# A change to a kernel

A Trainium2 kernel in Tile for eight cores. Each change is traced through the code before it is run; then its result is given, and at the end why.

## The inputs

From the reference program:

~~~python
kernel_name = 'mk_seq_postln_d1_jaxref_r8_557d6e'
~~~

The reference program's inputs, by name, type and shape, before any split over the cores:

~~~text
L0_attn_x: bfloat16 [8, 512, 128]
L0_attn_Wq: bfloat16 [128, 128]
L0_attn_Wk: bfloat16 [128, 64]
L0_attn_Wv: bfloat16 [128, 64]
L0_attn_Wo: bfloat16 [128, 128]
L0_attn_lambda_q1: bfloat16 [4]
L0_attn_lambda_k1: bfloat16 [4]
L0_attn_lambda_q2: bfloat16 [4]
L0_attn_lambda_k2: bfloat16 [4]
L0_attn_rms_w: bfloat16 [8]
L0_ffn_router_w: bfloat16 [128, 8]
L0_ffn_router_b: bfloat16 [8]
L0_ffn_w1: bfloat16 [8, 128, 1024]
L0_ffn_w2: bfloat16 [8, 512, 128]
~~~

## The kernel

This version passes the check below.

~~~python
import math
import numpy as np
import concourse.bass as bass
import concourse.tile as tile
from concourse import mybir
from concourse.kernels.custom_comms.mesh import tile_mesh_allgather_device
F32 = mybir.dt.float32
F16 = mybir.dt.float16
BF16 = mybir.dt.bfloat16
ALU = mybir.AluOpType
ACT = mybir.ActivationFunctionType
AX = mybir.AxisListType
T = 512
E = 128
LAMBDA_INIT = 0.8 - 0.6 * math.exp(-0.3 * 12)
RMS_EPS = 1e-6
LN_EPS = 1e-5
def input_shard_spec():
    return {"L0_attn_x": (("core_a", "core_b", "hbm"), None, None)}
def rope_tables():
    inv = 1.0 / 10000.0 ** (np.arange(0, 4, 2, dtype=np.float32) / 4)
    fr = np.outer(np.arange(T, dtype=np.float32), inv)
    c, s = np.cos(fr).astype(np.float32), np.sin(fr).astype(np.float32)
    ct = np.stack([c[:, 0], c[:, 1], c[:, 0], c[:, 1]])
    st = np.stack([s[:, 0], s[:, 1], -s[:, 0], -s[:, 1]])
    return np.ascontiguousarray(ct), np.ascontiguousarray(st)
I32 = mybir.dt.int32
MAGIC = float(0x5F3759DF)
def row_mask():
    p = np.arange(128)
    return ((p[:, None] % 32) // 4 == np.arange(8)[None, :]).astype(np.float32)
def quad_mask():
    p = np.arange(128) // 4
    return (p[:, None] == p[None, :]).astype(np.float32)
SAFE_SCORE = 10.9
class K:
    pass
def rsqrt_ops(k, out, x, n, tag):
    V, wp = k.V, k.wp
    y = wp.tile([128, n], F32, name="rq_y_" + tag)
    t = wp.tile([128, n], F32, name="rq_t_" + tag)
    V.tensor_scalar(out=t[:].bitcast(I32), in0=x.bitcast(I32), scalar1=1, scalar2=None, op0=ALU.logical_shift_right)
    yield
    V.tensor_scalar(out=y[:].bitcast(I32), in0=t[:].bitcast(I32), scalar1=-1.0, scalar2=MAGIC, op0=ALU.mult, op1=ALU.add)
    yield
    for it in range(2):
        V.scalar_tensor_tensor(out=t[:], in0=y[:], scalar=-0.5, in1=y[:], op0=ALU.mult, op1=ALU.mult)
        yield
        V.tensor_tensor(out=t[:], in0=t[:], in1=x, op=ALU.mult)
        yield
        V.scalar_tensor_tensor(out=out if it else y[:], in0=t[:], scalar=1.5, in1=y[:], op0=ALU.add, op1=ALU.mult)
        yield
def run(ops):
    for _ in ops:
        pass
def weave(*gens):
    gens = list(gens)
    while gens:
        for g in list(gens):
            if next(g, gens) is gens:
                gens.remove(g)
def kernel(tc, ins, outs):
    nc = tc.nc
    out = outs[0]
    with (
        tc.sbuf_pool(name="const", bufs=1) as cp,
        tc.sbuf_pool(name="work", bufs=2) as wp,
        tc.sbuf_pool(name="pt", bufs=8) as pp,
    ):
        k = K()
        k.V, k.S, k.G, k.PE = V, S, G, PE = nc.vector, nc.scalar, nc.gpsimd, nc.tensor
        k.cp, k.wp, k.nc = cp, wp, nc
        k.ins, k.out = ins, out
        load(tc, k, ins)
        k.x1 = cp.tile([128, 4, E], F32, name="x1")
        k.x1b = cp.tile([128, 4, E], BF16, name="x1b")
        k.ei = cp.tile([128, 4], F32, name="ei")
        k.es = cp.tile([128, 4], F32, name="es")
        k.oh3 = cp.tile([128, 8], F32, name="oh3")
        k.x1Tb = cp.tile([128, 128], BF16, name="x1Tb")
        k.lt = cp.tile([128, 3, 8], BF16, name="lt")
        k.ohb = cp.tile([128, 4, 8], BF16, name="ohb")
        k.ob = cp.tile([128, 4, E], BF16, name="ob")
        with tc.psum_pool(name="ps1", bufs=1) as ps1:
            with tc.psum_pool(name="scores", bufs=3) as k.scores:
                with tc.manual_schedule(engines={mybir.EngineType.PE, mybir.EngineType.DVE, mybir.EngineType.Activation}):
                    permute_weights(k)
                    project(tc, k, ps1)
                moe_constants(k)
                k.moe = Sparse(k, ps1)
                attention(tc, k, ps1, pp)
            with tc.psum_pool(name="banks", bufs=1) as k.banks:
                experts(tc, k)
            gather_out(tc, k)
def load(tc, k, ins):
    nc, cp, V, S, G = k.nc, k.cp, k.V, k.S, k.G
    ct, st = rope_tables()
    tab_d = nc.inline_tensor(np.ascontiguousarray(np.stack([ct, st], 1)), name="rope_tab")
    rm_d = nc.inline_tensor(row_mask().astype(np.float16), name="row_mask")
    S.preload_act_table(ACT.Exp)
    k.xt = xt = cp.tile([128, 4, E], BF16, name="xt")
    wq = cp.tile([128, 128], BF16, name="wq")
    wk = cp.tile([128, 64], BF16, name="wk")
    k.wv = wv = cp.tile([128, 64], BF16, name="wv")
    wo = cp.tile([128, 128], BF16, name="wo")
    k.tab = cp.tile([128, 2, T], F32, name="tab")
    k.rmask = cp.tile([128, 8], F16, name="rmask")
    x_v = ins["L0_attn_x"][0].rearrange("(j p) e -> p j e", p=128)
    nc.sync.dma_start(out=xt[:], in_=x_v)
    nc.scalar.dma_start(out=wk[:], in_=ins["L0_attn_Wk"][:, :])
    nc.scalar.dma_start(out=wq[:], in_=ins["L0_attn_Wq"][:, :])
    for lo, hi in ((0, 128), (128, 512)):
        nc.sync.dma_start(out=k.tab[:, :, lo:hi], in_=bass.AP(tab_d, lo, [[0, 32], [2 * T, 4], [T, 2], [1, hi - lo]]))
    nc.scalar.dma_start(out=k.rmask[:], in_=rm_d[:, :])
    nc.scalar.dma_start(out=wv[:], in_=ins["L0_attn_Wv"][:, :])
    nc.scalar.dma_start(out=wo[:], in_=ins["L0_attn_Wo"][:, :])
    k.idb = cp.tile([128, 128], BF16, name="idb")
    k.idf = cp.tile([128, 128], F32, name="idf")
    for t in (k.idb, k.idf):
        G.memset(t[:], 1.0)
        G.affine_select(out=t[:], in_=t[:], compare_op=ALU.is_equal, fill=0.0, base=0,
                        pattern=[[1, 128]], channel_multiplier=-1)
    k.id16 = cp.tile([128, 128], F16, name="id16")
    k.mhalf = cp.tile([128, 4], F32, name="mhalf")
    G.memset(k.mhalf[:], -0.5)
    k.iota8 = cp.tile([128, 8], F32, name="iota8")
    G.iota(k.iota8[:], pattern=[[1, 8]], base=0, channel_multiplier=0, allow_small_or_imprecise_dtypes=True)
    rw = cp.tile([128, 8], BF16, name="rw")
    k.rb = cp.tile([128, 8], BF16, name="rb")
    rms = cp.tile([128, 1], BF16, name="rms")
    lam = cp.tile([128, 4, 4], BF16, name="lam")
    for i, n in enumerate(("q1", "k1", "q2", "k2")):
        nc.sync.dma_start(out=lam[:, i, :], in_=bass.AP(ins["L0_attn_lambda_" + n], 0, [[0, 128], [1, 4]]))
    nc.sync.dma_start(out=rms[:], in_=bass.AP(ins["L0_attn_rms_w"], 0, [[0, 16], [1, 8], [1, 1]]))
    nc.sync.dma_start(out=rw[:], in_=ins["L0_ffn_router_w"][:, :])
    nc.sync.dma_start(out=k.rb[:], in_=bass.AP(ins["L0_ffn_router_b"], 0, [[0, 128], [1, 8]]))
    k.quad = cp.tile([128, 128], F16, name="quad")
    nc.sync.dma_start(out=k.quad[:], in_=nc.inline_tensor(quad_mask().astype(np.float16), name="quad_mask")[:, :])
    k.wq, k.wk = wq, wk
    k.w1 = w1 = cp.tile([128, 8, 1024], BF16, name="w1")
    k.w2 = w2 = cp.tile([128, 8, 4, 128], BF16, name="w2")
    for e in range(0, 8, 2):
        nc.sync.dma_start(out=w1[:, e:e + 2, :], in_=ins["L0_ffn_w1"][e:e + 2].rearrange("e p f -> p e f"))
    for e in range(0, 8, 4):
        nc.sync.dma_start(out=w2[:, e:e + 4], in_=ins["L0_ffn_w2"][e:e + 4].rearrange("e (k p) d -> p e k d", p=128))
    k.late = lam, wo, rms, rw
def permute_weights(k):
    cp, V, S, wq, wk = k.cp, k.V, k.S, k.wq, k.wk
    k.wqp = wqp = cp.tile([128, 2, 128], BF16, name="wqp")
    k.wkp = wkp = cp.tile([128, 2, 128], BF16, name="wkp")
    wq_v = wq[:].rearrange("p (a r1 rep i d) -> p r1 i a rep d", a=4, r1=2, rep=2, i=2)
    wk_v = wk[:].rearrange("p (a r1 i d) -> p r1 i a d", a=4, r1=2, i=2)
    for r1 in range(2):
        for dst, v, eng in ((wkp, wk_v, V.tensor_copy), (wqp, wq_v, S.copy)):
            d = dst[:, :, 64 * r1:64 * r1 + 64].rearrange("p v (i a rep d) -> p v i a rep d", i=2, a=4, rep=2)
            src = v[:, r1].unsqueeze(3).broadcast_to([128, 2, 4, 2, 4]) if dst is wkp else v[:, r1]
            eng(out=d[:, 0], in_=src)
            eng(out=d[:, 1, :, :, :, 0:2], in_=src[:, :, :, :, 2:4])
            eng(out=d[:, 1, :, :, :, 2:4], in_=src[:, :, :, :, 0:2])
def project(tc, k, ps):
    cp, wp, V, S, G, PE = k.cp, k.wp, k.V, k.S, k.G, k.PE
    xT = cp.tile([128, T], BF16, name="xT")
    kq = cp.tile([128, 2, T], F16, name="kq")
    k.qc = kq[:, 1, :]
    k.kq = kq
    k.ksm = cp.tile([128, 8, T], F16, name="ksm")
    k.vext = cp.tile([128, 4, 8, 9], F16, name="vext")
    G.memset(k.vext[:], 1.0)
    xtp = ps.tile([128, T], BF16, name="mm")
    for j in range(4):
        PE.transpose(xtp[:, 128 * j:128 * j + 128], k.xt[:, j, :], k.idb[:])
    V.tensor_copy(out=xT[:, 0:128], in_=xtp[:, 0:128])
    V.tensor_copy(out=xT[:, 128:512], in_=xtp[:, 128:512])
    for pi in range(4):
        piece(k, ps, xT, kq, pi)
        if pi == 0:
            vp = ps.tile([128, 4, 64], F32, name="pv")
            for j in range(4):
                PE.matmul(vp[:, j, :], lhsT=xT[:, 128 * j:128 * j + 128], rhs=k.wv[:], start=True, stop=True)
            S.copy(out=k.vext[:, :, :, 0:8], in_=vp[:].rearrange("p j (g d) -> p j g d", g=8))
    late_constants(k)
def late_constants(k):
    cp, V, G, S = k.cp, k.V, k.G, k.S
    lam, wo, rms, rw = k.late
    lp = cp.tile([128, 2, 4], F32, name="lp")
    lsum = cp.tile([128, 2], F32, name="lsum")
    k.nlam = cp.tile([128, 1], F32, name="nlam")
    lv = lam[:].rearrange("p (m w) d -> p m w d", m=2)
    V.tensor_tensor(out=lp[:], in0=lv[:, :, 0, :], in1=lv[:, :, 1, :], op=ALU.mult)
    V.tensor_reduce(out=lsum[:], in_=lp[:], axis=AX.X, op=ALU.add)
    k.lsum = lsum
    k.wof = cp.tile([128, 128], F32, name="wof")
    V.tensor_scalar(out=k.wof[:], in0=wo[:], scalar1=rms[:, 0:1], scalar2=None, op0=ALU.mult)
    V.tensor_scalar(out=k.wof[:], in0=k.wof[:], scalar1=1.0 - LAMBDA_INIT, scalar2=None, op0=ALU.mult)
    k.rwf = cp.tile([128, 8], F32, name="rwf")
    V.tensor_copy(out=k.rwf[:], in_=rw[:])
    V.tensor_copy(out=k.id16[:], in_=k.idb[:])
def lambda_ops(k):
    lexp = k.cp.tile([128, 2], F32, name="lexp")
    return [
        ("A", 0.0, lambda: k.S.activation(out=lexp[:], in_=k.lsum[:], func=ACT.Exp)),
        ("D", 0.0, lambda: k.V.scalar_tensor_tensor(out=k.nlam[:], in0=lexp[:, 1:2], scalar=-LAMBDA_INIT, in1=lexp[:, 0:1], op0=ALU.add, op1=ALU.subtract)),
    ]
def piece(k, ps, xT, kq, pi):
    wp, V, G, PE = k.wp, k.V, k.G, k.PE
    n = 128
    lo, hi = n * pi, n * pi + n
    pr = ps.tile([128, 2, 2, 128], F32, name="pv" if pi % 2 else "mm")
    for u, wt in enumerate((k.wkp, k.wqp)):
        for v in range(2):
            PE.matmul(pr[:, u, v, :], lhsT=wt[:, v, :], rhs=xT[:, lo:hi], start=True, stop=True)
    m = wp.tile([128, 2, 2, 128], F32, name="m")
    V.tensor_tensor(out=m[:], in0=pr[:], in1=k.tab[:, :, lo:hi].unsqueeze(1).broadcast_to([128, 2, 2, n]), op=ALU.mult)
    V.tensor_tensor(out=kq[:, :, lo:hi], in0=m[:, :, 0, :], in1=m[:, :, 1, :], op=ALU.add)
    for j0, eng in ((0, V), (4, V if pi < 2 else G)):
        eng.tensor_tensor(out=k.ksm[:, j0:j0 + 4, lo:hi], in0=kq[:, 0, lo:hi].unsqueeze(1).broadcast_to([128, 4, n]),
                          in1=k.rmask[:, j0:j0 + 4].unsqueeze(2).broadcast_to([128, 4, n]), op=ALU.mult)
def attention(tc, k, ps1, pp):
    V, S, G, PE = k.V, k.S, k.G, k.PE
    work = []
    for tb in range(4):
        chunks = []
        for rr in (0, 2):
            dg = [(j, tb) for j in range(8)]
            of = [(j, sb) for j in range(8) for sb in range(tb)]
            chunks.append([[bl[4 * i:4 * i + 4] for i in range(len(bl) // 4)] for bl in (dg, of)])
        diag = [((rr, bk), (rr + 1, bk)) for bi in range(2) for rr in (0, 2) for bk in [chunks[rr // 2][0][bi]]]
        off = [((rr, bk), (rr + 1, bk)) for bi in range(2 * tb) for rr in (0, 2) for bk in [chunks[rr // 2][1][bi]]]
        order = []
        for i in range(4):
            order.append(diag[i])
            order += off[i:i + 1]
        order += off[4:]
        n = len(order)
        work += [(tb, c, n, ch) for c, ch in enumerate(order)]
    pvs = {}
    scs, pts = {}, {}
    active = []
    def qk(i):
        tb, c, n, ch = work[i]
        sc = scs[i] = k.scores.tile([128, 2, 512], F32, name="sc")
        for u in range(4):
            for half, (r, bl) in enumerate(ch):
                j, sb = bl[u]
                PE.matmul(sc[:, half, 128 * u:128 * u + 128],
                          lhsT=k.ksm[32 * r:32 * r + 32, j, 128 * sb:128 * sb + 128],
                          rhs=k.qc[32 * r:32 * r + 32, 128 * tb:128 * tb + 128], start=True, stop=True)
    def ex(i):
        tb, c, n, ch = work[i]
        pt = pts[i] = pp.tile([128, 2, 512], F16, name="pt")
        S.activation(out=pt[:], in_=scs[i][:], func=ACT.Exp, scale=0.5)
        if ch[0][1][0][1] == tb:
            G.affine_select(out=pt[:], in_=pt[:], compare_op=ALU.is_ge, fill=0.0, base=0,
                            pattern=[[0, 8], [1, 128]], channel_multiplier=-1)
    def is_diag(i):
        tb, c, n, ch = work[i]
        return ch[0][1][0][1] == tb
    def lag(i):
        tb, c = work[i][:2]
        return (3 if is_diag(i) else 2) + (tb > 0 and c < 2)
    done = {}
    def pvm(i):
        tb, c, n, ch = work[i]
        if tb not in pvs:
            pvs[tb] = ps1.tile([128, 512], F32, name="pv")
            done[tb] = 0
        pv = pvs[tb]
        for half, (r, bl) in enumerate(ch):
            for u in range(4):
                j, sb = bl[u]
                a, rep, r1, ii = j // 2, j % 2, r // 2, r % 2
                g = 2 * a + r1
                m = (2 * g + rep) * 2 + ii
                PE.matmul(pv[:, 9 * m:9 * m + 9], lhsT=pts[i][:, half, 128 * u:128 * u + 128],
                          rhs=k.vext[:, sb, g, :], start=(done[tb] == 0),
                          stop=(done[tb] == 8 * n - 1), skip_group_check=True)
                done[tb] += 1
        if done[tb] == 8 * n:
            ops = block_ops(tc, k, ps1, tb, pv)
            if tb < 3:
                active.append([0, post(ops)])
            else:
                k.last_ops = [o for o in ops if not isinstance(o, int)]
    def steps():
        for it in list(active):
            if it[0] > 0:
                it[0] -= 1
                continue
            w = next(it[1], None)
            if w is None:
                active.remove(it)
            else:
                it[0] = w - 1
    N = len(work)
    queue = []
    active.append([4, post(lambda_ops(k))])
    active.append([7, post(guard_ops(tc, k, ps1))])
    with tc.manual_schedule(engines={mybir.EngineType.PE, mybir.EngineType.Activation}):
        qk(0)
        qk(1)
        for i in range(N + 2):
            if i < N:
                ex(i)
                queue.append(i)
            if i + 2 < N:
                qk(i + 2)
            for q in list(queue):
                if i - q >= lag(q):
                    queue.remove(q)
                    pvm(q)
            if i < N:
                steps()
        for it in active:
            run(it[1])
    with tc.If(k.safe < 128, preferred_fallthrough_block=True):
        shifted_attention(tc, k, ps1, pvs[3])
def experts(tc, k):
    with tc.manual_schedule(engines={mybir.EngineType.PE, mybir.EngineType.Activation, mybir.EngineType.DVE, mybir.EngineType.Pool}):
        silu_table = k.cp.tile([128, 1], F32, name="silu_table")
        k.S.activation(out=silu_table[:], in_=k.exl2[:, 0:1], func=ACT.Silu)
        tail(k)
def guard_ops(tc, k, ps1):
    V, PE, wp = k.V, k.PE, k.wp
    n2 = wp.tile([128, 2], F32, name="n2", bufs=1)
    sq = wp.tile([128, 2, T], F16, name="nsq", bufs=1)
    ok = wp.tile([128, 1], F16, name="okf", bufs=1)
    oki = k.cp.tile([128, 1], I32, name="oki")
    t = {}
    def norms():
        n = k.scores.tile([128, 2, 512], F32, name="sc")
        for u in range(2):
            PE.matmul(n[:, u, :], lhsT=k.quad[:], rhs=sq[:, u, :], start=True, stop=True)
        V.tensor_reduce(out=n2[:], in_=n[:], axis=AX.X, op=ALU.max)
    def count():
        t["n"] = ps1.tile([128, 512], F32, name="mm")
        PE.matmul(t["n"][:, 0:1], lhsT=k.ones16[:], rhs=ok[:], start=True, stop=True)
        V.tensor_copy(out=oki[:], in_=t["n"][:, 0:1])
    def load_flag():
        with tc.block():
            k.safe = k.nc.values_load(oki[0:1, 0:1])
    def op(fn):
        return ("D", 0.0, fn)
    return [
        op(lambda: V.tensor_tensor(out=sq[:], in0=k.kq[:], in1=k.kq[:], op=ALU.mult)), 2,
        op(norms),
        op(lambda: V.tensor_tensor(out=n2[:, 0:1], in0=n2[:, 0:1], in1=n2[:, 1:2], op=ALU.mult)),
        op(lambda: V.tensor_scalar(out=ok[:], in0=n2[:, 0:1], scalar1=4.0 * SAFE_SCORE ** 2, scalar2=None, op0=ALU.is_le)), 3,
        op(count), 6,
        op(load_flag),
    ]
def shifted_attention(tc, k, ps1, pv3):
    V, S, G, PE, wp = k.V, k.S, k.G, k.PE, k.wp
    pvx = wp.tile([128, 4, 288], F32, name="pvx", bufs=1)
    mask = wp.tile([128, 4, T], F32, name="fmask", bufs=1)
    G.memset(mask[:], 0.0)
    G.affine_select(out=mask[:], in_=mask[:], compare_op=ALU.is_ge, fill=-3e38, base=0, pattern=[[128, 4], [-1, T]], channel_multiplier=1)
    qm = wp.tile([128, 4, T], F16, name="fqm", bufs=1)
    G.memset(qm[:], 0.0)
    for r in range(4):
        G.tensor_copy(out=qm[32 * r:32 * r + 32, r, :], in_=k.qc[32 * r:32 * r + 32, :])
    with tc.For_i(0, 4) as tb, tc.For_i(0, 4) as a, tc.For_i(0, 2) as rep:
        for r in range(4):
            sc = k.scores.tile([128, 2, 512], F32, name="sc")
            PE.matmul(sc[:, 0, :], lhsT=qm[:, r, bass.ds(tb * 128, 128)],
                      rhs=k.ksm[:, bass.ds(a * 2 + rep, 1), :].rearrange("p j t -> p (j t)"), start=True, stop=True)
            s = wp.tile([128, T], F32, name="fs")
            V.scalar_tensor_tensor(out=s[:], in0=sc[:, 0, :], scalar=0.5, in1=mask[:, bass.ds(tb, 1), :].rearrange("p j t -> p (j t)"), op0=ALU.mult, op1=ALU.add)
            mx = wp.tile([128, 1], F32, name="fmx")
            V.tensor_reduce(out=mx[:], in_=s[:], axis=AX.X, op=ALU.max)
            V.tensor_scalar(out=s[:], in0=s[:], scalar1=mx[:, 0:1], scalar2=None, op0=ALU.subtract)
            p = wp.tile([128, T], F16, name="fp")
            S.activation(out=p[:], in_=s[:], func=ACT.Exp)
            pT = ps1.tile([128, T], F16, name="mm")
            for b in range(4):
                PE.transpose(pT[:, 128 * b:128 * b + 128], p[:, 128 * b:128 * b + 128], k.id16[:])
            pt = wp.tile([128, T], F16, name="fpt")
            V.tensor_copy(out=pt[:], in_=pT[:])
            for b in range(4):
                PE.matmul(sc[:, 1, 0:9], lhsT=pt[:, 128 * b:128 * b + 128],
                          rhs=k.vext[:, b, bass.ds(a * 2 + r // 2, 1), :].rearrange("p g d -> p (g d)"), start=(b == 0), stop=(b == 3))
            V.tensor_copy(out=pvx[:, bass.ds(tb, 1), bass.ds((a * 8 + rep * 2 + (4 * (r // 2) + r % 2)) * 9, 9)], in_=sc[:, 1, 0:9])
    for tb in range(3):
        run(post(block_ops(tc, k, ps1, tb, pvx[:, tb, :])))
    V.tensor_copy(out=pv3[:, 0:288], in_=pvx[:, 3, :])
class Plan:
    def __init__(self):
        self.nodes = []
    def add(self, eng, dur, fn, deps=(), more=0.0, take=None, give=None, key=None):
        self.nodes.append(dict(eng=eng, dur=dur, fn=fn, deps=list(deps), more=more, key=key, take=take, give=give, start=None, end=None))
        return len(self.nodes) - 1
    def issue(self, room, begin):
        rest = [0.0] * len(self.nodes)
        for i in reversed(range(len(self.nodes))):
            n = self.nodes[i]
            rest[i] = max(rest[i] + n["dur"], n["dur"] + n["more"])
            for d in n["deps"]:
                assert d < i
                rest[d] = max(rest[d], rest[i] + (0.2 if self.nodes[d]["eng"] != n["eng"] else 0.13 if n["eng"] in "DG" else 0.06))
        for n, r in zip(self.nodes, rest):
            n["rank"] = -r - LEAD.get(n["key"], 0.0)
        free = dict(begin)
        left = list(range(len(self.nodes)))
        ret = {r: [] for r in room}
        order = []
        while left:
            cand = {}
            for i in left:
                n = self.nodes[i]
                if any(self.nodes[d]["end"] is None for d in n["deps"]):
                    continue
                st = free[n["eng"]]
                for d in n["deps"]:
                    dn = self.nodes[d]
                    st = max(st, dn["end"] + (0.2 if dn["eng"] != n["eng"] else 0.13 if n["eng"] in "DG" else 0.06))
                if n["take"] and room[n["take"]] == 0:
                    if not ret[n["take"]]:
                        continue
                    st = max(st, min(ret[n["take"]]) + 0.2)
                cand.setdefault(n["eng"], []).append((st, n["rank"], i))
            picks = []
            for eng, c in cand.items():
                first = min(c)[0]
                rank, st, i = min((rank, st, i) for st, rank, i in c if st <= first + SLACK[eng])
                fill = [(r, s, j) for s, r, j in c if s + max(self.nodes[j]["dur"], 0.07) <= st + 0.04 and s < st]
                picks.append(min(fill) if fill else (rank, st, i))
            _, st, i = min(picks, key=lambda p: (p[1], p[0], p[2]))
            n = self.nodes[i]
            left.remove(i)
            n["start"], n["end"] = st, st + n["dur"]
            free[n["eng"]] = st + max(n["dur"], 0.07)
            if n["take"]:
                if room[n["take"]]:
                    room[n["take"]] -= 1
                else:
                    ret[n["take"]].remove(min(ret[n["take"]]))
            if n["give"]:
                ret[n["give"]].append(n["end"])
            order.append(i)
        for i in sorted(order, key=lambda i: (self.nodes[i]["start"], order.index(i))):
            self.nodes[i]["fn"]()
        return max(n["end"] for n in self.nodes)
SLACK = {"P": 0.3, "A": 0.3, "D": 0.25, "G": 0.3, "S": 0.0}
def tail(k):
    pl, moe = Plan(), k.moe
    V, S, G = k.V, k.S, k.G
    dn = Dense(k, moe.ps1)
    add = pl.add
    prev = ()
    x1t = oh = None
    for o in k.last_ops:
        prev = (add(*o, deps=prev, key="O" if x1t else "X"),)
        if o[0] == "A" and x1t is None:
            x1t = prev
    oh = prev
    prev = ()
    for o in prob_ops(k, 2, k.exl2):
        prev = (add(*o, deps=prev, key="E"),)
    es2 = (add("G", 0.25, lambda: G.tensor_copy(out=moe.esb[:], in_=k.es[:, 0:NB]), deps=prev),)
    low = add("G", 0.9, moe.low_part)
    names = {"count": add("P", 0.25, moe.count, key="R")}
    for name, dur, after, _, fn in moe.rank_ops():
        names[name] = add("D", dur, fn, deps=[names[a] for a in after], key="R")
    w1o = add("S", 6.4, lambda: None, deps=(names["load"],))
    w2o = add("S", 3.7, lambda: None, deps=(w1o,))
    prev = (names["slots"],)
    perms = [add("D", 0.36, lambda tb=tb: moe.permute(tb), deps=prev, key="R") for tb in range(NB)]
    g0 = add("P", 1.28, lambda: moe.gather(0), key="G", deps=perms, take="bank")
    g1 = add("P", 0.8, lambda: moe.gather(1), key="G1", deps=perms, take="bank")
    xs0 = add("A", 0.48, lambda: moe.gathered(0), key="G", deps=(g0,), give="bank")
    xs1 = add("A", 0.32, lambda: moe.gathered(1), key="G1", deps=(g1,))
    sb = add("P", 1.0, moe.slot_prob, key="B", deps=(g1,) + es2)
    sbc = add("D", 0.14, moe.slot_prob_copy, key="B", deps=(sb, xs1), give="bank")
    dg = add("A", 0.95, moe.diag, key="T", deps=prev)
    sp = add("P", 0.32, moe.slots_row, key="T", deps=(dg, g1), take="bank")
    sl = add("A", 0.37, moe.slots_copy, key="T", deps=(sp,), give="bank")
    pts = [add("G" if b < POOL_PT else "D", 1.22 if b < POOL_PT else 0.23, lambda b=b: moe.transposed(b), deps=(sl,), key="T2") for b in range(7)]
    def unit(src, args, deps, n, pe, how, key):
        ua = add("P", pe / 2, lambda: src.up(*args, 0), deps=deps, take="bank", key=key)
        ug = add("P", pe / 2, lambda: src.up(*args, 1), deps=(ua,), take="bank", key=key)
        a = add("A", 0.05 + n / 1200, lambda: src.act(*args), deps=(ua,), give="bank", key=key)
        if how == "D":
            return add("D", 0.07 + n / 960, lambda: src.mul(*args, how), deps=(a, ug), give="bank", key=key)
        c = add("A", 0.05 + n / 1200, lambda: src.gcopy(*args), deps=(ug,), give="bank", key=key)
        return add("G" if how == "P" else "D", 1.15 * n / 512 if how == "P" else 0.07 + n / 1920, lambda: src.mul(*args, how), deps=(a, c), key=key)
    lo_us = [unit(moe, (f, 0, 512), (xs0,), 512, 0.43, how, "L%d" % f) for f, how in zip(range(4), LO)]
    hi_us = [unit(moe, (f, 512, NSLOT), (xs1, w1o), 320, 0.32, how, "H%d" % f) for f, how in zip(range(4), HI)]
    d0 = add("P", 0.65, lambda: moe.down(0, 4, 0), key="Y", deps=lo_us, take="pv")
    d1 = add("P", 0.65, lambda: moe.down(4, 8, 0), key="Y", deps=lo_us + [d0])
    y0 = add("A", 0.66, lambda: moe.down_copy(0, 8, 0), key="Y", deps=(d0, d1, sbc), give="pv")
    d2 = add("P", 0.9, lambda: moe.down(0, NOV, 512), key="Y2", deps=hi_us + [y0, w2o], take="bank")
    y1 = add("A", 0.48, lambda: moe.down_copy(0, NOV, 512), key="Y2", deps=(d2,), give="bank")
    zr = add("P", 1.19, moe.residual, key="Z", deps=(y0, low), take="pv")
    zb = add("P", 0.8, lambda: moe.unsort(0, 4), key="Z1", deps=(zr, y0, *pts[0:4]))
    z = add("P", 0.6, lambda: moe.unsort(4, 7), key="Z2", deps=(zb, y1, *pts[4:7]))
    prev = (z,)
    for eng, dur, fn, give in moe.finish_ops():
        prev = (add(eng, dur, fn, deps=prev, more=A_AHEAD, give=give, key="F"),)
    last = d = None
    for e, how in zip(range(8), LAST):
        u = unit(dn, (e,), x1t, 512, 0.53, how, "D%d" % e)
        d = add("P", 0.3, lambda e=e: dn.down(e), key="D%d" % e, deps=(u,) + oh + ((d,) if e else ()), take="y")
        deps = (d,) + oh + ((last,) if last is not None else ())
        last = add("D", 0.263, lambda e=e: dn.acc_add(e), key="C", deps=deps, more=1.9, give="y")
    pl.issue(dict(bank=5, pv=1, y=2), dict(P=0.7, A=0.5, D=0.7, G=0.0, S=0.0))
    dn.finish()
def gather_out(tc, k):
    nc = k.nc
    parts = [(lo, hi, k.cp.tile([128, 8, (hi - lo) * 128], BF16, name="every%d" % lo)) for lo, hi in ((0, 3), (3, 4))]
    with tc.collective(replica_groups=[list(range(8))], shared_outs=[every[:] for _, _, every in parts], sems=2) as cc:
        for (lo, hi, every), sem in zip(parts, cc.sems):
            cc.remote_dma_broadcast_einops(every[:], k.ob[:, lo:hi].rearrange("p j e -> p (j e)"), remote_sem=sem, repeat="R p f -> S p R f")
            cc.wait_inc(sem, 16, acquire=[every[:]])
    for lo, hi, every in parts:
        for b in range(0, 8, 4):
            if hi - lo == 1:
                (nc.scalar if b else nc.sync).dma_start(out=k.out[b:b + 4, 128 * lo:128 * hi, :].rearrange("b p e -> p b e"), in_=every[:, b:b + 4, :])
            else:
                for c in range(b, b + 4):
                    nc.sync.dma_start(out=k.out[c, 128 * lo:128 * hi, :].rearrange("(p j) e -> p (j e)", p=128), in_=every[:, c, :])
def block_ops(tc, k, ps1, tb, pv):
    wp, V, S, G, PE = k.wp, k.V, k.S, k.G, k.PE
    ops, t = [], {}
    def op(eng, dur, fn):
        ops.append((eng, dur, fn))
    def new(name, shape, dtype=F32):
        t[name] = wp.tile(shape, dtype, name=name)
        return t[name]
    pvv = pv[:, 0:288].rearrange("p (m c) -> p m c", c=9)
    op("D", 0.265, lambda: V.reciprocal(out=new("rl", [128, 32])[:], in_=pvv[:, :, 8]))
    op("D", 0.335, lambda: V.tensor_tensor(out=new("am", [128, 32, 8])[:], in0=pvv[:, :, 0:8], in1=t["rl"][:].unsqueeze(2).broadcast_to([128, 32, 8]), op=ALU.mult))
    def amv(i):
        return t["am"][:].rearrange("p (h i) d -> p h i d", i=2)[:, :, i, :]
    op("D", 0.263, lambda: V.scalar_tensor_tensor(out=new("at", [128, 16, 8])[:], in0=amv(1), scalar=k.nlam[:, 0:1], in1=amv(0), op0=ALU.mult, op1=ALU.add))
    op("D", 0.202, lambda: V.tensor_tensor(out=new("sq", [128, 16, 8])[:], in0=t["at"][:], in1=t["at"][:], op=ALU.mult))
    op("D", 0.202, lambda: V.tensor_reduce(out=new("ss", [128, 16])[:], in_=t["sq"][:], axis=AX.X, op=ALU.add))
    op("D", 0.077, lambda: V.tensor_scalar(out=t["ss"][:], in0=t["ss"][:], scalar1=0.125, scalar2=RMS_EPS, op0=ALU.mult, op1=ALU.add))
    def rsqrt_list(dst, src, n, tag):
        box = []
        def start():
            box.append(rsqrt_ops(k, dst(), src(), n, tag))
            next(box[0])
        op("D", 0.08, start)
        for _ in range(7):
            op("D", 0.08, lambda: next(box[0], None))
    rsqrt_list(lambda: new("rs", [128, 16])[:], lambda: t["ss"][:], 16, "rms")
    op("D", 0.202, lambda: V.tensor_tensor(out=new("an", [128, 16, 8])[:], in0=t["at"][:], in1=t["rs"][:].unsqueeze(2).broadcast_to([128, 16, 8]), op=ALU.mult))
    ops.append(6)
    def mm():
        t["ms"] = ps1.tile([128, 512], F32, name="mm")
        return t["ms"]
    op("P", 0.213, lambda: PE.transpose(mm()[:, 0:128], t["an"][:].rearrange("p h d -> p (h d)"), k.idf[:]))
    op("D", 0.2, lambda: V.tensor_copy(out=new("anT", [128, 128])[:], in_=t["ms"][:, 0:128]))
    ops.append(2)
    op("P", 0.426, lambda: PE.matmul(mm()[:, 0:128], lhsT=t["anT"][:], rhs=k.wof[:], start=True, stop=True))
    op("D", 0.2, lambda: V.tensor_tensor(out=new("h", [128, 128])[:], in0=t["ms"][:, 0:128], in1=k.xt[:, tb, :], op=ALU.add))
    x1 = k.x1[:, tb, :]
    op("D", 0.2, lambda: V.bn_stats(out=new("st6a", [128, V.BN_STATS_DIM])[:], in_=t["h"][:]))
    op("D", 0.075, lambda: V.bn_aggr(out=new("mva", [128, 2])[:], in_=t["st6a"][:]))
    new_rs = lambda: new("rsa", [128, 1])[:]
    if tb == 3:
        op("G", 0.175, lambda: G.tensor_scalar(out=new_rs(), in0=t["mva"][:, 1:2], scalar1=LN_EPS, scalar2=None, op0=ALU.add))
        op("G", 0.505, lambda: G.tensor_tensor(out=t["rsa"][:], in0=t["rsa"][:], in1=k.mhalf[:, 0:1], op=ALU.pow))
    else:
        op("D", 0.07, lambda: V.tensor_scalar(out=new("vea", [128, 1])[:], in0=t["mva"][:, 1:2], scalar1=LN_EPS, scalar2=None, op0=ALU.add))
        rsqrt_list(new_rs, lambda: t["vea"][:], 1, "lna")
    op("D", 0.256, lambda: V.tensor_scalar(out=x1, in0=t["h"][:], scalar1=t["mva"][:, 0:1], scalar2=t["rsa"][:, 0:1], op0=ALU.subtract, op1=ALU.mult))
    ops.append(4 if tb == 2 else 5)
    op("P", 0.213, lambda: PE.transpose(mm()[:, 0:128], x1, k.idf[:]))
    op("D", 0.2, lambda: V.tensor_copy(out=new("x1T", [128, 128])[:], in_=t["ms"][:, 0:128]))
    if tb < 3:
        op("D", 0.135, lambda: V.tensor_copy(out=k.x1b[:, tb, :], in_=x1))
    else:
        op("A", 0.16, lambda: S.copy(out=k.x1Tb[:], in_=t["ms"][:, 0:128]))
    ops.append(2)
    op("P", 0.1, lambda: PE.matmul(mm()[:, 0:8], lhsT=t["x1T"][:], rhs=k.rwf[:], start=True, stop=True))
    op("D", 0.077, lambda: V.tensor_tensor(out=new("lg", [128, 8])[:], in0=t["ms"][:, 0:8], in1=k.rb[:], op=ALU.add))
    op("D", 0.15, lambda: V.max_with_indices(out_max=new("mx", [128, 8])[:], out_indices=new("mi", [128, 8], mybir.dt.uint32)[:], in_=t["lg"][:]))
    ei = k.ei[:, tb:tb + 1]
    op("D", 0.07, lambda: V.tensor_copy(out=ei, in_=t["mi"][:, 0:1]))
    if tb < 3:
        op("D", 0.133, lambda: V.tensor_scalar(out=k.ohb[:, tb, :], in0=k.iota8[:], scalar1=ei, scalar2=None, op0=ALU.is_equal))
        op("D", 0.133, lambda: V.tensor_scalar(out=k.lt[:, tb, :], in0=k.iota8[:], scalar1=ei, scalar2=None, op0=ALU.is_lt))
    exl = k.exl2 if tb == 2 else wp.tile([128, 8], F32, name="exl")
    op("D", 0.133, lambda: V.tensor_scalar(out=exl[:], in0=t["lg"][:], scalar1=t["mx"][:, 0:1], scalar2=None, op0=ALU.subtract))
    if tb == 2:
        return ops
    ops.append(2)
    return ops + prob_ops(k, tb, exl)
def prob_ops(k, tb, exl):
    wp, V, S = k.wp, k.V, k.S
    ops, t = [], {"exl": exl}
    def op(eng, dur, fn):
        ops.append((eng, dur, fn))
    def new(name, shape, dtype=F32):
        t[name] = wp.tile(shape, dtype, name=name)
        return t[name]
    es = k.es[:, tb:tb + 1]
    if tb < 2:
        op("A", 0.1, lambda: S.activation(out=t["exl"][:], in_=t["exl"][:], func=ACT.Exp))
    else:
        op("A", 0.1, lambda: S.activation(out=new("rth", [128, 8])[:], in_=t["exl"][:], func=ACT.Tanh, scale=0.5))
        op("D", 0.073, lambda: V.tensor_scalar(out=new("rdn", [128, 8])[:], in0=t["rth"][:], scalar1=-1.0, scalar2=1.0, op0=ALU.mult, op1=ALU.add))
        op("D", 0.119, lambda: V.reciprocal(out=t["rdn"][:], in_=t["rdn"][:]))
        op("D", 0.077, lambda: V.scalar_tensor_tensor(out=t["exl"][:], in0=t["rth"][:], scalar=1.0, in1=t["rdn"][:], op0=ALU.add, op1=ALU.mult))
    op("D", 0.077, lambda: V.tensor_reduce(out=es, in_=t["exl"][:], axis=AX.X, op=ALU.add))
    op("D", 0.075, lambda: V.reciprocal(out=es, in_=es))
    if tb == 3:
        op("D", 0.194, lambda: V.tensor_scalar(out=k.oh3[:], in0=k.iota8[:], scalar1=k.ei[:, 3:4], scalar2=es, op0=ALU.is_equal, op1=ALU.mult))
    return ops
def post(ops):
    for o in ops:
        if isinstance(o, int):
            yield o
        else:
            o[2]()
    yield 1
class Dense:
    def __init__(self, k, ps1):
        self.k, self.ps1 = k, ps1
        self.acc = k.wp.tile([128, 128], F32, name="acc", bufs=1)
        self.prev = k.x1[:, 3, :]
        self.u, self.ag, self.th, self.gb, self.y = {}, {}, {}, {}, {}
    def up(self, e, h):
        k, PE = self.k, self.k.PE
        ag = self.ag[e, h] = k.banks.tile([128, 512], F32, name="bank", bufs=5)
        for f in range(4):
            PE.matmul(ag[:, 128 * f:128 * f + 128], lhsT=k.w1[:, e, 512 * h + 128 * f:512 * h + 128 * f + 128], rhs=k.x1Tb[:], start=True, stop=True)
    def act(self, e):
        self.th[e] = self.k.wp.tile([128, 512], BF16, name="dth", bufs=8)
        self.k.S.activation(out=self.th[e][:], in_=self.ag[e, 0][:], func=ACT.Silu)
    def gcopy(self, e):
        self.gb[e] = self.k.wp.tile([128, 512], BF16, name="dgb", bufs=8)
        self.k.S.copy(out=self.gb[e][:], in_=self.ag[e, 1][:])
    def mul(self, e, how):
        k = self.k
        u = self.u[e] = k.wp.tile([128, 512], BF16, name="du", bufs=8)
        in1 = self.ag[e, 1][:] if how == "D" else self.gb[e][:]
        (k.G if how == "P" else k.V).tensor_tensor(out=u[:], in0=self.th[e][:], in1=in1, op=ALU.mult)
    def down(self, e):
        k, PE = self.k, self.k.PE
        ms = self.y[e] = (k.banks.tile([128, 512], F32, name="y", bufs=1) if e % 2 else self.ps1.tile([128, 512], F32, name="mm"))[:, 0:128]
        for f in range(4):
            PE.matmul(ms, lhsT=self.u[e][:, 128 * f:128 * f + 128], rhs=k.w2[:, e, f, :], start=(f == 0), stop=(f == 3))
    def acc_add(self, e):
        self.k.V.scalar_tensor_tensor(out=self.acc[:], in0=self.y[e], scalar=self.k.oh3[:, e:e + 1], in1=self.prev, op0=ALU.mult, op1=ALU.add)
        self.prev = self.acc[:]
    def finish(self):
        layernorm(self.k, self.k.ob[:, 3, :], self.acc[:], "d")
NB = 3
BS = 64
NOV = 5
POOL_PT = 1
A_AHEAD = 6.0
LO, HI, LAST = "DDAD", "ADDD", "DAPDDPPP"
LEAD = {"B": 5.2, "C": 19.4, "D0": 2.1, "D1": -2.4, "D2": 1.7, "D3": 3.8, "D4": -18.8, "D5": -18.6, "D6": 13.5, "D7": -27.8, "E": -25.8, "F": 7.8, "G": 33.7, "G1": 8.2, "H0": -21.1, "H1": 21.9, "H2": 15.9, "H3": 27.2, "L0": 34.5, "L1": -4.3, "L2": 22.4, "L3": -4.2, "O": 6.8, "R": 8.8, "T": -23.8, "T2": -5.7, "X": -1.0, "Y": 29.5, "Y2": -41.4, "Z": -48.9, "Z1": 49.1, "Z2": -0.8}
NSLOT = 8 * BS + NOV * BS
def moe_constants(k):
    cp, V, G = k.cp, k.V, k.G
    k.tri = cp.tile([128, 128], BF16, name="tri")
    k.ones = cp.tile([128, 128], BF16, name="ones")
    k.ones16 = cp.tile([128, 128], F16, name="ones16")
    G.memset(k.ones[:], 1.0)
    G.memset(k.ones16[:], 1.0)
    G.affine_select(out=k.tri[:], in_=k.ones[:], compare_op=ALU.is_ge, fill=0.0, base=-1,
                    pattern=[[1, 128]], channel_multiplier=-1)
    k.iotas = cp.tile([128, NSLOT], F16, name="iotas")
    G.iota(k.iotas[:], pattern=[[1, NSLOT]], base=0, channel_multiplier=0, allow_small_or_imprecise_dtypes=True)
    k.iotap = cp.tile([128, 7], F32, name="iotap")
    G.iota(k.iotap[:], pattern=[[128, 7]], base=0, channel_multiplier=1, allow_small_or_imprecise_dtypes=True)
    k.thr = cp.tile([128, 8, NOV], F32, name="thr")
    G.iota(k.thr[:], pattern=[[0, 8], [BS, NOV]], base=BS, channel_multiplier=0, allow_small_or_imprecise_dtypes=True)
    k.sel = cp.tile([128, NB, NB, 128], BF16, name="sel")
    for tb in range(NB):
        for c in range(NB):
            G.affine_select(out=k.sel[:, tb, c, :], in_=k.ones[:], compare_op=ALU.is_equal, fill=0.0, base=c - 128 * tb,
                            pattern=[[NB, 128]], channel_multiplier=-1)
    k.kio = cp.tile([128, NOV, 8], F32, name="kio")
    G.iota(k.kio[:], pattern=[[1, NOV], [0, 8]], base=0, channel_multiplier=0, allow_small_or_imprecise_dtypes=True)
    k.exl2 = cp.tile([128, 8], F32, name="exl2")
    k.cum = cp.tile([128, 4, 12], F32, name="cum")
    G.memset(k.cum[:], 0.0)
    k.w1o = cp.tile([128, NOV, 1024], BF16, name="w1o")
    k.w2o = cp.tile([128, NOV, 4, 128], BF16, name="w2o")
class Sparse:
    def __init__(self, k, ps1):
        self.k, self.ps1 = k, ps1
        cp, wp = k.cp, k.wp
        self.xs = cp.tile([128, NSLOT], BF16, name="xs")
        self.us = cp.tile([128, 4, NSLOT], BF16, name="us")
        self.permT = cp.tile([128, 7, 128 * NB], BF16, name="permT")
        self.x1l = cp.tile([128, NB, 128], BF16, name="x1l")
        self.esb = cp.tile([128, NB], BF16, name="esb")
        self.ess = cp.tile([128, 7], F32, name="ess")
        self.ys = cp.tile([128, 7, 128], BF16, name="ys")
        self.perm = cp.tile([128, NB, NSLOT], BF16, name="perm")
        self.slot = cp.tile([128, NB], F32, name="slot")
        self.xp, self.ag, self.th, self.gb = {}, {}, {}, {}
        k.G.memset(self.ys[:, 6, :], 0.0)
    def count(self):
        k, PE = self.k, self.k.PE
        self.rk = rk = self.ps1.tile([128, 512], F32, name="mm")
        for t2 in range(NB):
            PE.matmul(rk[:, 8 * NB:8 * NB + 8], lhsT=k.ones[:], rhs=k.ohb[:, t2, :], start=(t2 == 0), stop=(t2 == NB - 1))
        for tb in range(NB):
            for t2 in range(tb + 1):
                PE.matmul(rk[:, 8 * tb:8 * tb + 8], lhsT=(k.tri if t2 == tb else k.ones)[:], rhs=k.ohb[:, t2, :],
                          start=(t2 == 0), stop=(t2 == tb))
    def rank_ops(self):
        k, nc, wp, V, cum = self.k, self.k.nc, self.k.wp, self.k.V, self.k.cum
        n8 = [128, NB, 8]
        ei = k.ei[:, 0:NB]
        slot = self.slot
        c1 = wp.tile([128, 8, NOV], F32, name="c1")
        m1 = wp.tile(n8, F32, name="m1s")
        rank = wp.tile([128, NB], F32, name="rank")
        m2 = wp.tile(n8, F32, name="m2s")
        bs = wp.tile([128, NB], F32, name="bs")
        cst = wp.tile([128, NB], F32, name="cst")
        c2 = wp.tile([128, NOV, 8], F32, name="c2")
        je = wp.tile([128, NOV], F32, name="je")
        jei = wp.tile([128, NOV], I32, name="jei")
        ob = cum[:, 0, 4:12]
        TT, TS, STT, RED = V.tensor_tensor, V.tensor_scalar, V.scalar_tensor_tensor, V.tensor_reduce
        def cums(i, d):
            return lambda: TT(out=cum[:, i + 1, 4:12], in0=cum[:, i, 4:12], in1=cum[:, i, 4 - d:12 - d], op=ALU.add)
        def load():
            TS(out=jei[:], in0=je[:], scalar1=7.0, scalar2=None, op0=ALU.min)
            eids = []
            for o in range(NOV):
                eid = nc.sync.value_load(jei[0:1, o:o + 1], min_val=0, max_val=7)
                eids.append(eid)
                nc.sync.dma_start(out=k.w1o[:, o, :], in_=k.ins["L0_ffn_w1"][bass.ds(eid, 1)].rearrange("e p f -> p (e f)"))
            for o, eid in enumerate(eids):
                nc.sync.dma_start(out=k.w2o[:, o], in_=k.ins["L0_ffn_w2"][bass.ds(eid, 1)].rearrange("e (k p) d -> p (e k) d", p=128))
        return [
            ("m1", 0.09, ["count"], 1, lambda: TT(out=m1[:], in0=self.rk[:, 0:8 * NB].rearrange("p (t e) -> p t e", e=8), in1=k.ohb[:, 0:NB, :], op=ALU.mult)),
            ("c1", 0.11, ["m1"], 1, lambda: TT(out=c1[:], in0=self.rk[:, 8 * NB:8 * NB + 8].unsqueeze(2).broadcast_to([128, 8, NOV]), in1=k.thr[:], op=ALU.is_gt)),
            ("rank", 0.09, ["m1"], 1, lambda: RED(out=rank[:], in_=m1[:], axis=AX.X, op=ALU.add)),
            ("ob", 0.11, ["c1"], 1, lambda: RED(out=ob, in_=c1[:], axis=AX.X, op=ALU.add)),
            ("cst", 0.07, [], 1.2, lambda: TS(out=cst[:], in0=ei, scalar1=-float(BS), scalar2=float(7 * BS), op0=ALU.mult, op1=ALU.add)),
            ("m2", 0.09, ["ob"], 1, lambda: TT(out=m2[:], in0=ob.unsqueeze(1).broadcast_to(n8), in1=k.lt[:, 0:NB, :], op=ALU.mult)),
            ("slot", 0.07, ["rank"], 1.1, lambda: STT(out=slot[:], in0=ei, scalar=float(BS), in1=rank[:], op0=ALU.mult, op1=ALU.add)),
            ("bs", 0.09, ["m2"], 1, lambda: RED(out=bs[:], in_=m2[:], axis=AX.X, op=ALU.add)),
            ("bs2", 0.07, ["bs", "cst"], 1, lambda: STT(out=bs[:], in0=bs[:], scalar=float(BS), in1=cst[:], op0=ALU.mult, op1=ALU.add)),
            ("bs3", 0.07, ["bs2", "rank"], 1, lambda: STT(out=bs[:], in0=rank[:], scalar=float(BS), in1=bs[:], op0=ALU.is_ge, op1=ALU.mult)),
            ("slots", 0.07, ["bs3", "slot"], 1, lambda: TT(out=slot[:], in0=slot[:], in1=bs[:], op=ALU.add)),
            ("cum1", 0.08, ["ob"], 1.5, cums(0, 1)),
            ("cum2", 0.08, ["cum1"], 1.5, cums(1, 2)),
            ("cum3", 0.08, ["cum2"], 1.5, cums(2, 4)),
            ("c2", 0.11, ["cum3"], 1.5, lambda: TT(out=c2[:], in0=cum[:, 3, 4:12].unsqueeze(1).broadcast_to([128, NOV, 8]), in1=k.kio[:], op=ALU.is_le)),
            ("je", 0.11, ["c2"], 1.5, lambda: RED(out=je[:], in_=c2[:], axis=AX.X, op=ALU.add)),
            ("load", 0.07, ["je"], 1.5, load),
        ]
    def permute(self, tb):
        k = self.k
        k.V.tensor_scalar(out=self.perm[:, tb, :], in0=k.iotas[:], scalar1=self.slot[:, tb:tb + 1], scalar2=None, op0=ALU.is_equal)
    def gather(self, part):
        k = self.k
        lo, hi = ((0, 512), (512, NSLOT))[part]
        self.xp[part] = k.banks.tile([128, 512], F32, name="bank", bufs=5)
        for tb in range(NB):
            k.PE.matmul(self.xp[part][:, 0:hi - lo], lhsT=k.x1b[:, tb, :], rhs=self.perm[:, tb, lo:hi], start=(tb == 0), stop=(tb == NB - 1))
    def gathered(self, part):
        lo, hi = ((0, 512), (512, NSLOT))[part]
        self.k.S.copy(out=self.xs[:, lo:hi], in_=self.xp[part][:, 0:hi - lo])
    def diag(self):
        k = self.k
        self.dg = k.wp.tile([128, NB, 128], F16, name="dg", bufs=1)
        for tb in range(NB):
            k.S.activation(out=self.dg[:, tb, :], in_=k.id16[:], func=ACT.Copy, scale=self.slot[:, tb:tb + 1])
    def slots_row(self):
        self.sp = self.k.banks.tile([128, 512], F32, name="bank", bufs=5)
        self.k.PE.matmul(self.sp[:, 0:128 * NB], lhsT=self.k.ones16[:], rhs=self.dg[:].rearrange("p t c -> p (t c)"), start=True, stop=True)
    def slots_copy(self):
        self.sl = self.k.wp.tile([128, 128 * NB], F16, name="sl", bufs=1)
        self.k.S.copy(out=self.sl[:], in_=self.sp[:, 0:128 * NB])
    def transposed(self, b):
        (self.k.G if b < POOL_PT else self.k.V).tensor_scalar(out=self.permT[:, b, :], in0=self.sl[:], scalar1=self.k.iotap[:, b:b + 1], scalar2=None, op0=ALU.is_equal)
    def up(self, f, lo, hi, h):
        k, PE = self.k, self.k.PE
        ag = self.ag[f, lo, h] = k.banks.tile([128, 512], F32, name="bank", bufs=5)
        for e in range((hi - lo) // BS):
            w = k.w1[:, e, :] if lo == 0 else k.w1o[:, e, :]
            PE.matmul(ag[:, BS * e:BS * e + BS], lhsT=w[:, 512 * h + 128 * f:512 * h + 128 * f + 128], rhs=self.xs[:, lo + BS * e:lo + BS * e + BS], start=True, stop=True)
    def act(self, f, lo, hi):
        th = self.th[f, lo] = self.k.wp.tile([128, 512], BF16, name="th", bufs=8)
        self.k.S.activation(out=th[:, 0:hi - lo], in_=self.ag[f, lo, 0][:, 0:hi - lo], func=ACT.Silu)
    def gcopy(self, f, lo, hi):
        gb = self.gb[f, lo] = self.k.wp.tile([128, 512], BF16, name="gb", bufs=8)
        self.k.S.copy(out=gb[:, 0:hi - lo], in_=self.ag[f, lo, 1][:, 0:hi - lo])
    def mul(self, f, lo, hi, how):
        k, n = self.k, hi - lo
        in1 = self.ag[f, lo, 1][:, 0:n] if how == "D" else self.gb[f, lo][:, 0:n]
        (k.G if how == "P" else k.V).tensor_tensor(out=self.us[:, f, lo:hi], in0=self.th[f, lo][:, 0:n], in1=in1, op=ALU.mult)
    def low_part(self):
        k = self.k
        k.G.tensor_tensor(out=self.x1l[:], in0=k.x1[:, 0:NB, :], in1=k.x1b[:, 0:NB, :], op=ALU.subtract)
    def slot_prob(self):
        for b in range(7):
            n = 128 if b < 6 else 64
            for tb in range(NB):
                self.k.PE.matmul(self.xp[1][0:n, 448 + b:449 + b], lhsT=self.perm[:, tb, 128 * b:128 * b + n], rhs=self.esb[:, tb:tb + 1],
                                 start=(tb == 0), stop=(tb == NB - 1))
    def slot_prob_copy(self):
        self.k.V.tensor_copy(out=self.ess[:, 0:6], in_=self.xp[1][:, 448:454])
        self.k.V.tensor_copy(out=self.ess[0:64, 6:7], in_=self.xp[1][0:64, 454:455])
    def down(self, e0, e1, lo):
        k = self.k
        if e0 == 0:
            self.yp = k.banks.tile([128, 512], F32, name="bank", bufs=5) if lo else self.ps1.tile([128, 512], F32, name="pv")
        for e in range(e0, e1):
            w = k.w2o[:, e] if lo else k.w2[:, e]
            p0 = 64 * (e % 2)
            c = e // 2 * 128
            for f in range(4):
                k.PE.matmul(self.yp[p0:p0 + 64, c:c + 128], lhsT=self.us[:, f, lo + BS * e:lo + BS * e + BS], rhs=w[:, f, :], start=(f == 0), stop=(f == 3))
    def down_copy(self, e0, e1, lo):
        k, ys, yp = self.k, self.ys, self.yp
        for e in range(e0, e1, 2):
            n, c = (128 if e + 1 < e1 else 64), e // 2
            b = lo // 128 + c
            k.S.activation(out=ys[0:n, b, :], in_=yp[0:n, 128 * c:128 * c + 128], func=ACT.Copy, scale=self.ess[0:n, b:b + 1])
    def residual(self):
        k = self.k
        self.z = self.ps1.tile([128, 512], F32, name="pv")
        for c in range(NB):
            for i, src in enumerate((k.x1b, self.x1l)):
                for tb in range(NB):
                    k.PE.matmul(self.z[:, 128 * c:128 * c + 128], lhsT=k.sel[:, tb, c, :], rhs=src[:, tb, :],
                                start=(c == i == tb == 0), stop=False, skip_group_check=True)
    def unsort(self, b0, b1):
        v = self.permT[:].rearrange("p b (q c) -> p b c q", c=NB)
        for c in range(NB):
            for b in range(b0, b1):
                self.k.PE.matmul(self.z[:, 128 * c:128 * c + 128], lhsT=v[:, b, c, :], rhs=self.ys[:, b, :],
                                 start=False, stop=(b == 6 and c == NB - 1), skip_group_check=True)
    def finish_ops(self):
        k, V, G, wp = self.k, self.k.V, self.k.G, self.k.wp
        st6 = wp.tile([128, NB, V.BN_STATS_DIM], F32, name="st6s")
        mv = wp.tile([128, NB, 2], F32, name="mvs")
        rs = wp.tile([128, NB], F32, name="rss")
        ops = []
        for tb in range(NB):
            ops.append(("D", 0.2, lambda tb=tb: V.bn_stats(out=st6[:, tb, :], in_=self.z[:, 128 * tb:128 * tb + 128]), None))
        for tb in range(NB):
            ops.append(("D", 0.075, lambda tb=tb: V.bn_aggr(out=mv[:, tb, :], in_=st6[:, tb, :]), None))
        ops.append(("G", 0.18, lambda: G.tensor_scalar(out=rs[:], in0=mv[:, :, 1], scalar1=LN_EPS, scalar2=None, op0=ALU.add), None))
        ops.append(("G", 0.83, lambda: G.tensor_tensor(out=rs[:], in0=rs[:], in1=k.mhalf[:, 0:NB], op=ALU.pow), None))
        for tb in range(NB):
            ops.append(("D", 0.256, lambda tb=tb: V.tensor_scalar(out=k.ob[:, tb, :], in0=self.z[:, 128 * tb:128 * tb + 128], scalar1=mv[:, tb, 0:1], scalar2=rs[:, tb:tb + 1], op0=ALU.subtract, op1=ALU.mult), None))
        return ops
def layernorm(k, out, h, tag, pool=True):
    V, G, wp = k.V, k.G, k.wp
    if len(h.shape) == 2:
        out, h = out.unsqueeze(1), h.unsqueeze(1)
    n = h.shape[1]
    st6 = wp.tile([128, n, V.BN_STATS_DIM], F32, name="st6" + tag)
    mv = wp.tile([128, n, 2], F32, name="mv" + tag)
    for i in range(n):
        V.bn_stats(out=st6[:, i, :], in_=h[:, i, :])
        V.bn_aggr(out=mv[:, i, :], in_=st6[:, i, :])
    rs = wp.tile([128, n], F32, name="rs" + tag)
    if pool:
        G.tensor_scalar(out=rs[:], in0=mv[:, :, 1], scalar1=LN_EPS, scalar2=None, op0=ALU.add)
        G.tensor_tensor(out=rs[:], in0=rs[:], in1=k.mhalf[:, 0:n], op=ALU.pow)
    else:
        ve = wp.tile([128, n], F32, name="ve" + tag)
        V.tensor_scalar(out=ve[:], in0=mv[:, :, 1], scalar1=LN_EPS, scalar2=None, op0=ALU.add)
        run(rsqrt_ops(k, rs[:], ve[:], n, "ln" + tag))
    for i in range(n):
        V.tensor_scalar(out=out[:, i, :], in0=h[:, i, :], scalar1=mv[:, i, 0:1], scalar2=rs[:, i:i + 1], op0=ALU.subtract, op1=ALU.mult)
~~~

## The check

Each version is built for the chip and then run in the instruction-level simulator with its race detector on. The run must end, and the outputs must be finite and agree with the reference within bounds. A version can fail by a data race, a semaphore race, a deadlock, NaN or inf, wrong values, a read of memory that it has not written, or a refusal by the build. The simulator fills memory that was never written with NaN and refuses most reads of bytes that still belong to an earlier tile. Tile gives a tile its slot at its first write; tiles of one tag take their slots in the order in which the code first writes them, while other ready work may be reordered; a deadlock over slots is found when the kernel is built.

## Change 1, to the kernel above

~~~diff
--- before.py
+++ after.py
@@ -293,8 +293,8 @@
                 it[0] = w - 1
     N = len(work)
     queue = []
-    active.append([4, post(lambda_ops(k))])
-    active.append([7, post(guard_ops(tc, k, ps1))])
+    active.append([7, post(lambda_ops(k))])
+    active.append([9, post(guard_ops(tc, k, ps1))])
     with tc.manual_schedule(engines={mybir.EngineType.PE, mybir.EngineType.Activation}):
         qk(0)
         qk(1)
~~~

### Trace

1. The diff has one hunk, in `attention`. `active.append([4, post(lambda_ops(k))])` becomes 7, and `active.append([7, post(guard_ops(tc, k, ps1))])` becomes 9. These numbers are countdowns for `steps()`. The first shifts the write of `k.nlam` (with `lexp`, `lsum`). The second shifts `nsq`, `n2`, `okf`, `oki`, one tile of scores tag `sc`, one of `ps1` tag `mm`, and the load of `k.safe`. No shape changes.

2. Countdown rule. In `steps()`, `if it[0] > 0: it[0] -= 1; continue`, otherwise `next(it[1], None)` runs. An entry present from i=0 with count c is decremented at i=0..c-1 and first runs at i=c. So `lambda_ops` ran at i=4 before and runs at i=7 now; `guard_ops` ran at i=7 and runs at i=9 now. A yielded w sets `it[0] = w - 1`, so the next run comes w trips later.

3. Work lengths. For tb=0, `dg` has 8 blocks, giving 2 lists per rr, so `diag` has 4 entries; `off` has `range(2 * tb)` = none. n=4, with work indices 0..3. For tb=1, 2, 3, n = 8, 12, 16, so N=40.

4. Question: when does block 0 first read `k.nlam`? For tb=0 `lag` is `3 if is_diag(i)` plus nothing, so 3. `pvm(0)` comes at i=3, `pvm(1)` at i=4, `pvm(2)` at i=5, `pvm(3)` at i=6. Each `pvm` adds 2*4 = 8 to `done[0]`; after i=6 it is 32 = 8*4. Then `active.append([0, post(ops)])` happens at i=6, and `steps()` is called later in that same trip.

5. What `steps()` does at i=6 under the new numbers. `list(active)` holds lambda, guard, block 0. Lambda has been decremented at i=0..5 to 1; at i=6 it goes to 0 and `continue`s. Guard goes from 3 to 2. Block 0 has count 0, so `next` runs `post`. `post` stops only at an int, and the first int of `block_ops` is `ops.append(6)` after `an`. So this one call emits `rl`, `am`, `at`, `sq`, `ss`, the rsqrt chain and `an`. The op `at` is `V.scalar_tensor_tensor(... scalar=k.nlam[:, 0:1] ...)`: a read of `k.nlam` emitted at i=6.

6. Who writes `k.nlam` before that? `late_constants` only makes it: `k.nlam = cp.tile([128, 1], F32, name="nlam")`, with no write there. The sole writer is the second op of `lambda_ops`, `out=k.nlam[:]`, emitted at i=7. At count 4 it was emitted at i=4, two trips ahead of the reader; now it is one trip behind.

7. Could the scheduler put the write first anyway? Dependencies are tracked from the order in which the code issues accesses. A read issued before the write gives a write-after-read edge, holding the write behind the read. DVE is not in this `manual_schedule` set, yet that freedom cannot reverse an access dependency. The read therefore precedes the only write on every schedule. A tile also receives its slot at its first write, so at this read `nlam` has no bytes of its own. If the access were let through, fresh bytes would hold NaN and it would pass through `at` into `am`'s successors; the primary fault remains a read of an unwritten tile.

8. The guard on its own: sq at i=9, `norms` through `ok` at i=11, `count` at i=14, `load_flag` at i=20, all under N=40, so `k.safe` exists before `tc.If(k.safe < 128`.

9. Slots for the guard. At i=11 `qk(13)` has just been written, and `norms` takes the third-back `sc` slot, that of 11, whose `ex(11)` was emitted earlier in the same trip; its reader `V.tensor_reduce` follows directly. No cycle appears. At i=14 `count` takes `mm`; block 0 resumes at i=12 (yield 6) with the `an` transpose and its copy, and at i=14 (yield 2) with the `wof` matmul. Guard stands before block 0 in `active`, and each `mm` tile is written and read inside one `next`. These uses do not interleave.

10. Weighing: the guard move is harmless as traced. The lambda move makes block 0's `at` read `k.nlam` one trip before its only write, on every schedule. The forecast is a read of never-written memory, met while Tile handles that access or at the latest when the simulator executes it; NaN in an output is the secondary form, and a plain build refusal is less likely as the label.

Verdict before the run: it reads memory that it has not written, or goes out of bounds (chance of passing: 3 in 100).

### Result

The version read memory that it had not written, or went out of bounds.

~~~text
concourse.bass_interp.WorkerFailure: Worker process crashed during simulation: 1 (exit code 1), 2 (exit code 1), 3 (exit code 1), 4 (exit code 1), 5 (exit code 1), 6 (exit code 1), 7 (exit code 1), 8 (exit code 1)
Worker 1 raised RuntimeError: Attempt to read data for sbuf tensor nlam_242 (id: 46) accessed memory that's uninitialized
(The other workers' errors are in this exception's `raised`, and on stderr.)
~~~

## Trying a fix

Step 5 of the trace found this fault, with steps 4 and 6: the message's `nlam_242` is `k.nlam`, read by block 0's `at` at i=6, while `lambda_ops` with count 7 writes it at i=7. The lambda line alone is at fault. The largest count that still serves is 6, since that entry stands before block 0 in `active`.

~~~diff
--- before.py
+++ after.py
@@ -294,5 +294,5 @@
     N = len(work)
     queue = []
-    active.append([7, post(lambda_ops(k))])
+    active.append([6, post(lambda_ops(k))])
     active.append([9, post(guard_ops(tc, k, ps1))])
     with tc.manual_schedule(engines={mybir.EngineType.PE, mybir.EngineType.Activation}):
~~~

With count 6 the lambda entry runs at i=6, before block 0 in `list(active)`, so both its ops are issued ahead of `at`. The delay stays, at two trips instead of three, and the guard keeps 9. The risk left is the guard's `sc` and `mm` tiles at i=11 and i=14; each is written and read inside one call, so no slot cycle is expected. Numeric values do not change. Chance of passing: 91 in 100.

The patched version passed the check.

The run confirms that a lambda count of 6 is accepted together with a guard count of 9; the patched version was not run on a chip. The patch cures the fault: both lambda operations are emitted before `at`, with no extra wait. It gives up one trip of the intended delay and leaves no spare trip. By the code a count of 5 would also serve.

## Why change 1 failed

The deciding rule is that a VectorE instruction's read of a tile needs a write that the code issues before it. The simulator enforces it by refusing bytes that nothing has written, and Tile derives its dependencies from issue order, so it keeps a later write behind the read. Before the change count 4 protected these lines, with the write emitted two trips ahead of block 0.

A chip would be affected too, though this was not run: block 0's `at` would be formed with whatever bytes lay in that SBUF column, and nothing in the code makes them equal, at that point, to the value that `lambda_ops` later writes there.

The trace in hindsight. The forecast was right, and by the real cause. Steps 4 to 6 decided it, and they hold, as does the recount of N=40 and the guard trips 9, 11, 14 and 20.

Two statements are not borne out. Step 1 lists `lsum` with the shifted write; `lsum` is written in `late_constants`, which does not move, and only the read of it in `lambda_ops` is shifted. Step 7 says "at this read `nlam` has no bytes of its own"; the message names a placed SBUF tensor whose bytes are uninitialized, and the program reached simulation. Step 10 left open whether Tile or the simulator objects; the result settles it for the simulator. The guard count of 9, cleared in steps 8 and 9, stands in the patched version, which passed.

To carry over. When a countdown that staggers generator work is changed, compute the trip in which each sole writer is emitted and the trip of its first reader, including readers appended and run within one trip. Where both fall in the same trip, the order of the entries in the list decides. Here the lambda entry had to be emitted before block 0's turn in the `steps()` call at i=6; a count of 6 does that, since the lambda entry stands earlier in `active`, and the patched version passed with it.
